# A change to a kernel

A Trainium2 kernel in raw Bass. Each change is traced through the code before it is run; then its result is given, and at the end why.

## The inputs

The reference program's inputs, by name, type and shape:

~~~text
L0_attn_a_hidden_states: float32 [2, 512, 512]
L0_attn_a_q_codes: int32 [512, 4096]
L0_attn_a_q_scales: float32 [4, 4096]
L0_attn_a_k_codes: int32 [512, 1024]
L0_attn_a_k_scales: float32 [4, 1024]
L0_attn_a_v_codes: int32 [512, 1024]
L0_attn_a_v_scales: float32 [4, 1024]
L0_attn_a_o_codes: int32 [4096, 512]
L0_attn_a_o_scales: float32 [32, 512]
L0_attn_b_Wq: float32 [512, 512]
L0_attn_b_Wk: float32 [512, 128]
L0_attn_b_Wv: float32 [512, 128]
L0_attn_b_Wo: float32 [512, 512]
L0_ffn_gate_w: float32 [8, 512]
L0_ffn_lora_A: float32 [8, 64, 512]
L0_ffn_lora_B: float32 [8, 512, 64]
~~~

## The kernel

This version passes the check below. Parts that the changes do not touch are left out, as marked.

~~~python
from contextlib import ExitStack
import numpy as np
import concourse.bass as bass
from concourse import mybir
F32 = mybir.dt.float32
F16 = mybir.dt.float16
BF16 = mybir.dt.bfloat16
I32 = mybir.dt.int32
U32 = mybir.dt.uint32
ALU = mybir.AluOpType
ACT = mybir.ActivationFunctionType
AX = mybir.AxisListType.X
P = 128
B, S, D = 2, 512, 512
TOK = B * S
NT = TOK // P
ST = S // P
KT = D // P
EPS = 1e-5
A_HEADS, KV_HEADS, A_HD = 32, 8, 128
GROUP = A_HEADS // KV_HEADS
B_HEADS, B_HD = 32, 16
B_ST = 4 * B_HD
B_VD = B_HD + 1
# ... lines 25 to 27 left out
PROJ_DN = 2.0 ** -18
# ... lines 29 to 31 left out
MASKED = -1e30
LOWEST = -3e38
TRI = 10 * P
P_BLOCKS = 20
P_STEP = 6
HI_AT = [15, 10, 5, 0]
LO_AT = [4, 3, 2, 1]
# ... lines 39 to 44 stand in the diff
FIRST_HIGH = ("k", "q0", "q1", "q3", "q2", "v")
FIRST_POOL = ("k", "q0", "q1", "q2", "v")
PROJ = [("k", 0), ("q", 0), ("q", 1), ("q", 2), ("q", 3), ("v", 0), ("k", 1), ("q", 4), ("q", 5), ("q", 6), ("v", 1),
        ("q", 7)]
PROJ_AT = {name: i for i, name in enumerate(PROJ)}
V_AT = [PROJ_AT["v", b] for b in range(B)]
ROT_AT = [i for i, (n, _) in enumerate(PROJ) if n != "v"]
ROT_OF = {idx: u for u, idx in enumerate(ROT_AT)}
# ... lines 53 to 63 left out
TAIL_BANK = {3: 6, 4: 5, 5: 1, 6: 6, 7: 4}
T_OFF = {0: 0, 1: S, 3: S + 3 * P, 2: 2 * S}
LN_BANK = {0: (0, 1, 0, 1, 6, 1, 6, 6), 2: (2, 3, 2, 3, 2, 3, 2, 3)}
XN_BANK = {1: (3, 2), 3: (4, 3)}
HALF = NT // 2
# ... lines 69 to 71 left out
CTX_BANK = 5
# ... lines 73 to 81 left out
STEP_AT = {step: i for i, step in enumerate(B_STEPS)}
# ... lines 83 to 91 left out
LOTS = (("lora_a", "gate", "lora_b"), ("b_q", "b_kv", "b_o"))
WEIGHTS = LOTS[0] + LOTS[1]
W_COLS = {"lora_a": KT * EXPERTS * RANK, "lora_b": KT * D, "b_q": KT * D, "b_kv": KT * 2 * KV_HEADS * B_HD,
          "b_o": KT * D, "gate": KT * EXPERTS}
# ... lines 96 to 105 left out
def ring_place(kind, k):
    return RING.index(("n", (kind, k)) if (kind, k) in AHEAD else (kind, k))
def ring_bank(kind, k, start=False):
    return 7 if start and (kind, k) == ("q", 1) else RING_BANKS[ring_place(kind, k) % 4]
def ring_holder(kind, k, place):
    i = ring_place(kind, k) - 4
    while i >= -28:
        held, back = RING[i % 28], i < 0
        before = held[0] in ("cc", "oo")
# ... lines 115 to 128 left out
def build(nc, t_in, out):
    ctx = ExitStack()
    with ctx:
        def sb(name, shape, dt):
            return ctx.enter_context(nc.sbuf_tensor(name, shape, dt))
        def sem(name):
            return ctx.enter_context(nc.semaphore(name))
        banks = ctx.enter_context(nc.psum_tensor("bank", [P, 8, 512], F32))
        bank = [banks[:, i] for i in range(8)]
        x = sb("x", [P, NT, D], F32)
        xt = sb("xt", [P, 2, KT, TOK], F16)
        xt_hi, xt_lo = xt[:, 0], xt[:, 1]
# ... lines 141 to 149 stand in the diff
        minus_half = sb("minus_half", [P, 1], F32)
        one = sb("one", [P, 1], F32)
        bn = sb("bn", [P, NT, 6], F32)
        mv = sb("mv", [P, NT, 2], F32)
        rstd = sb("rstd", [P, NT], F32)
        w_peak = sb("w_peak", [P, 1], F32)
# ... lines 156 to 161 left out
        for i, n in enumerate(LOTS[1]):
            c0 = sum(W_COLS[m] for m in LOTS[1][:i])
            w_hi[n] = bw_hi[:, c0:c0 + W_COLS[n]]
            w_lo[n] = bw_lo[:, c0:c0 + W_COLS[n]]
# ... lines 166 to 196 left out
        ocode = sa("ocode", [P, GROUP, D], I32)
        ocode_f = ocode[:].bitcast(F32)
        oscale = sa("oscale", [P, GROUP, D], F32)
# ... lines 200 to 205 left out
        cos_a = sa("cos_a", [P, S], F32)
        sin_a = sa("sin_a", [P, S], F32)
        wq_hi = sa("wq_hi", [P, KT, 512], F16)
        wq_lo = sa("wq_lo", [P, KT, 512], F16)
        wkv_hi = sa("wkv_hi", [P, 2, KT, P], F16)
        wkv_lo = sa("wkv_lo", [P, 2, KT, P], F16)
        wo_hi = sa("wo_hi", [P, 2, GROUP, D], F16)
        wo_lo = sa("wo_lo", [P, 2, GROUP, D], F16)
        rt1 = sa("rt1", [P, 2, S], F32)
# ... lines 215 to 220 stand in the diff
        ctx_lo = arena[:, 6144:8192].bitcast(F16).rearrange("p (s n) -> p s n", s=8)
        k_hi = arena[:, 8192:8704].bitcast(F16).rearrange("p (s n) -> p s n", s=B)
        k_lo = arena[:, 8704:9216].bitcast(F16).rearrange("p (s n) -> p s n", s=B)
        v_hi = arena[:, 9216:9728].bitcast(F16).rearrange("p (s n) -> p s n", s=B)
        v_lo = arena[:, 9728:10240].bitcast(F16).rearrange("p (s n) -> p s n", s=B)
# ... lines 226 to 234 left out
        bv = sb("bv", [P, NT, KV_HEADS * B_VD + P // GROUP - B_VD + 1], F32)
        ctx_b = sb("ctx_b", [P, NT, D], F32)
        hs = sb("hs", [P, 2, D], F32)
        mt = sb("mt", [P, 3, 2, D], F16)
# ... lines 239 to 257 left out
        rq1 = staged("rq1", [P, 2, D], F32)
        rq2 = staged("rq2", [P, 2, D], F32)
        rk1, rk2 = (hs[:, 1, c0:c0 + 2 * P].rearrange("p (i n) -> p i n", i=2) for c0 in (0, 2 * P))
# ... lines 261 to 264 left out
        rden_b = sb("rden_b", [P, ST, GROUP], F32)
# ... lines 266 to 272 left out
        def a_rows(i, s):
            bk, o = a_bank(i, s)
            return bank[bk][:, o:o + (i + 1) * P]
# ... lines 276 to 279 left out
        d_const, d_ident, d_scale, d_out = (sem(n) for n in ("d_const", "d_ident", "d_scale", "d_out"))
# ... lines 281 to 284 left out
        consts, chain, amaxq_done, redq, invq_done, eight_done, act_ready, top_done = (
            sem(n) for n in ("consts", "chain", "amaxq_done", "redq", "invq_done", "eight_done", "act_ready", "top_done"))
# ... lines 287 to 297 left out
        s_ps, smax_done, shift_done, exp_done, rsum_down, rden_done, phi_done, plo_done = (sem(n) for n in (
            "s_ps", "smax_done", "shift_done", "exp_done", "rsum_down", "rden_done", "phi_done", "plo_done"))
# ... lines 300 to 316 left out
        def load_codes(eng, n, j):
            if n == "kv":
                for i, m in enumerate(n):
                    eng.dma_start(kvcode[:, i], t_in[f"{m}_codes"][bass.ds(j, 1)].rearrange("o p g n -> (o p) g n")
                                  ).then_inc(d_code[n], 16)
            else:
                eng.dma_start({"q": qcode, "o": ocode}[n][:],
                              t_in[f"{n}_codes"][bass.ds(j, 1)].rearrange("o p g n -> (o p) g n")
                              ).then_inc(d_code[n], 16)
        def load_scales(eng, n, j):
            if n == "kv":
                for i, m in enumerate(n):
                    eng.dma_start(kvscale[:, i].rearrange("p g n -> p (g n)"),
                                  t_in[f"{m}_scales"][bass.ds(j * 512, 512)].partition_broadcast(P)).then_inc(d_wscale[n], 16)
            else:
                eng.dma_start({"q": qscale, "o": oscale}[n][:].rearrange("p g n -> p (g n)"),
                              t_in[f"{n}_scales"][bass.ds(j * 2048, 2048)].partition_broadcast(P)).then_inc(d_wscale[n], 16)
# ... lines 334 to 343 stand in the diff
            sp.dma_start(scn, t_in["scales"]).then_inc(d_scale, 16)
            sp.dma_start(ident[:], t_in["ident"]).then_inc(d_ident, 16)
            for t in range(ST):
                sp.dma_start(x[:, t], x_in[:, t]).then_inc(d_x[t], 16)
            load_codes(sp, "q", 0)
# ... lines 349 to 354 stand in the diff
            for dst, src in ((cos_b, "cos_b"), (sin_b, "sin_b")):
                sp.dma_start(dst[:], t_in[src]).then_inc(d_table, 16)
            sp.dma_start(sel_f[:], t_in["sel"]).then_inc(d_sel, 16)
            def turn_head(j, s, first):
                sp.wait_ge(plo_done, 32 * j + 4 * s + 4)
                if not (first and s < 2):
                    sp.wait_ge(ctx_ps, 8 * j + s - 1)
                sp.dma_start_transpose(p_turned[:, s % 2], p_row[:, s % 2].rearrange("p c n -> p (c n)")
# ... lines 363 to 366 left out
            def turn_rows(c, t):
                sp.wait_ge(xt_done, NT * c + t + 1)
                sp.dma_start_transpose(xt[:, :, :, t * P:(t + 1) * P].rearrange("p i k n -> p (i k) n"),
                                       rows[:, t % 2].rearrange("p i n -> p (i n)")).then_inc(d_rows[t % 2], 16)
            def turn_hidden(ph, t):
                place, _ = m_place(ph, t)
                sp.wait_ge(mt_done, 2 * NT * ph + t + 1)
                if t >= 3:
                    sp.wait_ge(y_ps, 2 * NT * ph + t - 2)
                elif ph:
                    sp.wait_ge(y_ps, 2 * NT * ph)
                sp.dma_start_transpose(mt[:, place].rearrange("p i (k n) -> p (i k) n", n=P),
# ... lines 379 to 383 left out
            def turn_queries(t):
                sp.wait_ge(bq_lo, t + 1)
                sp.dma_start_transpose(qt_b[:, :, t * P:(t + 1) * P], q_stack[:, t % 2]).then_inc(d_q[t % 2], 16)
            def turn_keys(t):
                sp.wait_ge(bk_lo, t + 1)
                sp.dma_start_transpose(kt_b[:, :, t * P:(t + 1) * P], k_stack[:, t % 2]).then_inc(d_k[t % 2], 16)
            def turn_max(q, c):
                sp.wait_ge(bsplit_done, 2 * q + c + 1)
                if q >= 2:
                    sp.wait_ge(d_mrows[c][q % 2], 32 * (q // 2))
                sp.dma_start_transpose(m_turned[:, q % 2, c].rearrange("p (i n) -> p i n", n=P),
                                       m_stack[:, q % 2, c].rearrange("p i n -> p (i n)")).then_inc(d_mturn[c], 16)
            def place_max(q, c):
                j, b = set_place(q)
                sp.wait_ge(d_mturn[c], 16 * (q + 1))
                for f in range(2):
                    two = slice(f * P // 2 + MAX_AT, f * P // 2 + MAX_AT + 2)
                    sp.dma_start(qt_b[two, 2 * j + c, b * S:(b + 1) * S], m_turned[two, q % 2, c]
                                 ).then_inc(d_mrows[c][q % 2], 16)
            sp.wait_ge(stacks_set, 2)
# ... lines 404 to 428 left out
                turn_rows(3, t)
            o_out = out.rearrange("b s d -> (b s) d").rearrange("(t p) d -> p t d", p=P)
            for t in range(3):
                turn_hidden(1, t)
            for t in range(NT):
# ... lines 434 to 441 stand in the diff
            pool.memset(one[:], 1.0).then_inc(consts, 1)
            pool.memset(ones_q[:], 1.0).then_inc(consts, 1)
# ... lines 444 to 449 stand in the diff
                pool.tensor_tensor(rstd[:, t:t + 1], mv[:, t, 1:2], minus_half[:], ALU.pow).then_inc(ln_rstd, 1)
            def dequant(n, code, scale, hi, lo):
                pool.tensor_tensor(hi, code, scale, ALU.mult).then_inc(whi, 1)
                pool.tensor_tensor(code, code, scale, ALU.mult).then_inc(w32_done, 1)
                pool.wait_ge(whi, n + 1)
# ... lines 455 to 461 left out
            def deq_q(j, h, n):
                pool.wait_ge(q_code, j)
                pool.wait_ge(d_wscale["q"], 16 * j + 16)
                c = slice(h * P, (h + 1) * P)
                dequant(n, qcode_f[:, :, c], qscale[:, :, c], wq_hi[:, :, c], wq_lo[:, :, c]).then_inc(q_w, 1)
            def deq_o(j, half, g, n):
                pool.wait_ge(o_code, j + 1)
                pool.wait_ge(d_wscale["o"], 16 * j + 16)
                dequant(n, ocode_f[:, g], oscale[:, g], wo_hi[:, half, g], wo_lo[:, half, g]).then_inc(o_w, 1)
            def rope_add(j, name):
                u = ROT_OF[PROJ_AT[name]]
                pool.wait_ge(proj_read, 12 * j + PROJ_AT[name] + 1)
                pool.tensor_tensor(rt1[:, u % 2], rt1[:, u % 2], rt2[:, u % 2], ALU.add).then_inc(rot_ready, 1)
            def rope_lo(j, name):
                u = ROT_OF[PROJ_AT[name]]
                kind, i = name
                hi, lo = (k_hi, k_lo) if kind == "k" else (q_hi, q_lo)
                pool.wait_ge(rothi_done, 10 * j + u + 1)
                pool.tensor_tensor(lo[:, i], rt1[:, u % 2], hi[:, i], ALU.subtract).then_inc(rot_done, 1)
            def group(j, half, first, last):
                n0 = 10 * j
                rope_add(j, ("q", 2))
                if first:
                    first_low("v")
                    rope_lo(j, ("q", 2))
                    deq_o(j, half, 0, n0)
                    deq_o(j, half, 1, n0 + 1)
                else:
                    deq_o(j, half, 0, n0)
                    rope_lo(j, ("q", 2))
                rope_add(j, ("q", 3))
                if not first:
                    deq_o(j, half, 1, n0 + 1)
                rope_lo(j, ("q", 3))
                if first:
                    deq_o(j, half, 2, n0 + 2)
                rope_add(j, ("k", 1))
                if not first:
                    deq_o(j, half, 2, n0 + 2)
                rope_lo(j, ("k", 1))
                rope_add(j, ("q", 4))
                if not first:
                    deq_o(j, half, 3, n0 + 3)
                rope_lo(j, ("q", 4))
                if first:
                    deq_o(j, half, 3, n0 + 3)
# ... lines 508 to 530 left out
            def first_place(name):
# ... lines 532 to 534 left out
                c = slice(int(name[1]) * P, (int(name[1]) + 1) * P)
# ... lines 536 to 553 left out
            first_product("q0")
            first_product("q1")
            first_low("q0")
# ... lines 557 to 579 left out
            def w_low(n, part, parts):
                pool.wait_ge(whi_done, WEIGHTS.index(n) + 1)
                w = W_COLS[n] // parts
                c = slice(part * w, (part + 1) * w)
# ... lines 584 to 632 left out
            twice = float(np.full(2, MAX_W, np.float16).view(np.float32)[0])
# ... lines 634 to 643 left out
            def queries_rot(t):
                i2 = t % 2
                pool.wait_ge(bq_mul, t + 1)
                pool.tensor_tensor(rq1[:, i2], rq1[:, i2], rq2[:, i2], ALU.add).then_inc(bq_rot, 1)
            def keys_rot(t):
                i2 = t % 2
                pool.wait_ge(bk_mul, t + 1)
                pool.tensor_tensor(rk1[:, i2], rk1[:, i2], rk2[:, i2], ALU.add).then_inc(bk_rot, 1)
# ... lines 652 to 671 left out
            def b_keep(q, kt, loads):
                pool.wait_ge(bexp, LOADS * q + loads)
                home = GROUP * ((q + 1) % 2)
                block = pt[:, home:home + GROUP, T_OFF[kt]:T_OFF[kt] + P]
                pool.affine_select(block, block, [[0, GROUP], [1, P]], ALU.is_ge, 0.0, base=0, channel_multiplier=-1).then_inc(bkept, 1)
# ... lines 677 to 703 left out
        def _(act):
            def ln_hi(c, t):
                act.wait_ge(xt_ps, NT * (c // 2) + t + 1)
                act.activation(xt_hi[:, :, t * P:(t + 1) * P],
                               bank[LN_BANK[c][t]][:].rearrange("p (k n) -> p k n", k=KT),
# ... lines 709 to 714 left out
            def codes(j, n, code, code_f, loaded, count, done):
                act.wait_ge(loaded, count)
                for i, m in enumerate(n):
                    c = QUANT.index(m)
                    src, dst = (code[:, i], code_f[:, i]) if n == "kv" else (code[:], code_f[:])
                    last = act.activation(dst.rearrange("p a b -> p (a b)"), src.rearrange("p a b -> p (a b)"),
                                          ACT.Identity, bias=eight_q[:, c:c + 1], scale=inv_q[:, c:c + 1])
                last.then_inc(done, 1)
            def first_codes(name):
                c = QUANT.index(name[0])
                if name in ("k", "v"):
                    i = 0 if name == "k" else 1
                    src, dst = kvcode[:, i], kvcode_f[:, i]
                    act.wait_ge(d_code["kv"], 32)
                else:
                    h = slice(int(name[1]) * P, (int(name[1]) + 1) * P)
                    src, dst = qcode[:, :, h], qcode_f[:, :, h]
                    act.wait_ge(d_code["q"], 16)
                act.activation(dst, src, ACT.Identity, bias=eight_q[:, c:c + 1], scale=inv_q[:, c:c + 1]
                               ).then_inc(code_first, 1)
            def first_high(name):
# ... lines 736 to 742 left out
                else:
                    h = slice(int(name[1]) * P, (int(name[1]) + 1) * P)
# ... lines 745 to 753 left out
            act.wait_ge(consts, 4)
# ... lines 755 to 759 left out
            first_codes("q0")
# ... lines 761 to 765 left out
            first_high("q0")
# ... lines 767 to 771 left out
            def rope_hi(j, name):
                u = ROT_OF[PROJ_AT[name]]
                kind, i = name
                act.wait_ge(rot_ready, 10 * j + u + 1)
                act.activation((k_hi if kind == "k" else q_hi)[:, i], rt1[:, u % 2], ACT.Copy).then_inc(rothi_done, 1)
            def v_high(j, b):
                act.wait_ge(proj_ps, 12 * j + V_AT[b] + 1)
                act.activation(v_hi[:, b], bank[ring_bank("v", b)][:], ACT.Copy, scale=PROJ_DN
# ... lines 780 to 790 left out
            def b_exps(q, which):
                home = GROUP * ((q + 1) % 2)
                for i in which:
# ... lines 794 to 800 left out
                    if i < 8:
                        f, part, c = i % 2, i // 2 % 2, i // 4
                        act.activation(pt[:, home + 2 * c + f, part * S:(part + 1) * S], ps, ACT.Exp,
                                       scale=c_score_b[:, 0:1]).then_inc(bexp, 1)
                    else:
                        f = i - 8
                        act.activation(pt[:, home + f:home + f + 3:2, 2 * S:TRI], ps.rearrange("p (c n) -> p c n", c=2),
# ... lines 808 to 819 left out
            def ctx_high(j, kind, s):
                act.wait_ge(ctx_ps, 8 * j + s + 1)
                act.activation(ctx_hi[:, s], bank[ring_bank(kind, s)][:], ACT.Copy, scale=1.0 / P_UP
                               ).then_inc(ctxhi_done, 1)
            def next_kv_q(j, last):
                act.wait_ge(kv_w, 2 * j + 2)
                act.wait_ge(q_w, 4 * j + 4)
                if last:
                    for n in LOTS[0]:
                        act.dma_start(raw[n], t_in[n]).then_inc(d_raw[0], 16)
# ... lines 830 to 833 left out
            def next_o(j, last):
                act.wait_ge(o_w, 4 * j + 4)
                if last:
                    for n in LOTS[1]:
                        act.dma_start(raw[n], t_in[n]).then_inc(d_raw[1], 16)
# ... lines 839 to 944 left out
            def gate_exp(ph, h):
                ts = slice(h * HALF, (h + 1) * HALF)
                act.wait_ge(dif_done, 2 * ph + h + 1)
                act.activation(ex[:, ts], dif[:, ts], ACT.Exp, scale=c_gate[:, 0:1]).then_inc(ex_done, 1)
# ... lines 949 to 1012 left out
        def _(pe):
            def three(out_ap, a_hi, a_lo, b_hi, b_lo, k, n, stop=True):
                pe.matmul(out_ap, a_hi, b_hi, start=(k == 0), stop=False)
                pe.matmul(out_ap, a_hi, b_lo, start=False, stop=False)
                return pe.matmul(out_ap, a_lo, b_hi, start=False, stop=(stop and k == n - 1))
            def ln_t(c, t):
                pe.wait_ge(xn_ready, NT * c + t + 1)
# ... lines 1020 to 1026 stand in the diff
                for _ in range(n):
                    pe.matmul(bank[k][:, 0:S - P], mask_w[:, 0:P], mask_w[:, 0:S - P], start=True, stop=True)
            pe.wait_ge(d_ident, 16)
            pe.wait_ge(amaxq_done, 4)
            pe.transpose(bank[2][0:4, 0:P], amax_q[:], ident[:]).then_inc(redq, 1)
            pe.wait_ge(consts, 4)
            pe.wait_ge(top_done, 4)
            pe.matmul(bank[3][:, 0:4], ones_q[:], diag_q[:], start=True, stop=True).then_inc(redq, 1)
            pe.wait_ge(consts, 5)
# ... lines 1036 to 1040 left out
            def ring_wait(j, kind, k, place):
                held = ring_holder(kind, k, place)
                if held is None or place == "start" and (kind, k) == ("q", 1):
# ... lines 1044 to 1053 left out
            def project(j, kind, s, place):
                o_ap = bank[ring_bank(kind, s, place == "start")]
                ring_wait(-1 if place == "start" else j - ((kind, s) in AHEAD), kind, s, place)
                b = s if kind != "q" else s // GROUP
                cols = slice(b * S, (b + 1) * S)
                if (kind, s) == ("k", 0):
                    pe.wait_ge(kv_w, 2 * j + 1)
                if (kind, s) == ("v", 0):
                    pe.wait_ge(kv_w, 2 * j + 2)
                if kind == "q" and b == 0:
                    pe.wait_ge(q_w, 4 * j + s + 1)
                if (kind, s) == ("q", 3) and place == "first":
                    pe.wait_ge(proj_read, PROJ_AT["q", 1] + 1)
                if (kind, s) == ("k", 1) and place == "first":
                    pe.wait_ge(xt_done, NT)
                if kind == "v":
                    for t in range(ST):
                        c0 = (b * ST + t) * P
                        for g in range(KT):
                            mm = three(o_ap[:, t * P:(t + 1) * P], xt_hi[:, g, c0:c0 + P], xt_lo[:, g, c0:c0 + P],
                                       wkv_hi[:, 1, g], wkv_lo[:, 1, g], g, KT)
                else:
                    for g in range(KT):
                        hd = slice(s % GROUP * P, (s % GROUP + 1) * P)
                        a_hi, a_lo = ((wkv_hi[:, 0, g], wkv_lo[:, 0, g]) if kind == "k" else
                                      (wq_hi[:, g, hd], wq_lo[:, g, hd]))
                        mm = three(o_ap[:], a_hi, a_lo, xt_hi[:, g, cols], xt_lo[:, g, cols], g, KT)
                mm.then_inc(proj_ps, 1)
            def scores(j, s, first, zeros_to=None):
                b = s // GROUP
# ... lines 1084 to 1089 left out
                for i in A_ORDER:
                    bk, o = a_bank(i, s)
                    w = (i + 1) * P
                    if i == 3 and not (first and s < 2):
                        pe.wait_ge(plo_done, 4 * (n - 1))
                    if i == 0 and zeros_to is not None:
                        keep_busy(zeros_to, 8)
                    if i == 0 and not (first and s == 0):
# ... lines 1098 to 1110 stand in the diff
                    pe.wait_ge(proj_read, 12 * j + V_AT[b] + 1)
                ring_wait(ring_j, kind, s, place)
                pe.wait_ge(d_turned[s % 2], 64 * j + 16 * (s // 2) + 16)
                o_bank = bank[ring_bank(kind, s)]
                for kt in range(ST):
                    n = ST - kt
                    o_ap = o_bank[:, kt * P:S]
                    hi_at, lo_at = 15 - LO_STEP * kt, ST - kt
                    hi = p_turned[:, s % 2, hi_at:hi_at + n]
                    lo = p_turned[:, s % 2, lo_at:lo_at + LO_STEP * (n - 1) + 1:LO_STEP]
                    vs = slice(kt * P, (kt + 1) * P)
                    pe.matmul(o_ap, v_hi[:, b, vs], hi, start=(kt == 0), stop=False)
                    pe.matmul(o_ap, v_hi[:, b, vs], lo, start=False, stop=False)
                    mm = pe.matmul(o_ap, v_lo[:, b, vs], hi, start=False, stop=(kt == ST - 1))
                mm.then_inc(ctx_ps, 1)
            def a_out(j, half, kind, t, ring_j, place):
                b = t // ST
                ring_wait(ring_j, kind, t, place)
                if t == 0:
                    pe.wait_ge(o_w, 4 * j + 4)
                pe.wait_ge(ctx_done, 8 * j + GROUP * (b + 1))
                ts = slice((t % ST) * P, (t % ST + 1) * P)
                for hh in range(GROUP):
                    mm = three(bank[ring_bank(kind, t)][:], ctx_hi[:, b * GROUP + hh, ts],
                               ctx_lo[:, b * GROUP + hh, ts], wo_hi[:, half, hh], wo_lo[:, half, hh], hh, GROUP)
                mm.then_inc(o_ps, 1)
            def tail_out(t, heads):
                j, b = KV_HEADS - 1, t // ST
                if t == 6:
                    pe.wait_ge(o_added, NT * j + 4)
                if t == 7:
                    pe.wait_ge(ctx_done, 8 * j + 8)
                pe.wait_ge(ctx_done, 8 * j + GROUP * b + heads[-1] + 1)
                ts = slice((t % ST) * P, (t % ST + 1) * P)
                for hh in heads:
                    mm = three(bank[TAIL_BANK[t]][:], ctx_hi[:, b * GROUP + hh, ts], ctx_lo[:, b * GROUP + hh, ts],
                               wo_hi[:, 1, hh], wo_lo[:, 1, hh], hh, GROUP)
                if heads[-1] == GROUP - 1:
                    mm.then_inc(o_ps, 1)
            def tail():
                j = KV_HEADS - 1
                a_pv(j, "cc", 6, KV_HEADS, "tail")
                pe.wait_ge(ctx_done, 8 * j + 6)
                tail_out(3, range(GROUP))
                pe.wait_ge(ctx_done, 8 * j + 7)
                tail_out(4, range(GROUP - 1))
                a_pv(j, "cc", 7, KV_HEADS, "tail")
                pe.wait_ge(plo_done, 4 * 8 * KV_HEADS)
                tail_out(5, range(GROUP - 1))
                tail_out(4, (GROUP - 1,))
                tail_out(5, (GROUP - 1,))
                tail_out(6, range(GROUP))
                tail_out(7, range(GROUP))
            def group(j, half, place):
# ... lines 1165 to 1168 left out
                a_out(j - 1, 1 - half, "oo", 3, j, place)
# ... lines 1170 to 1177 left out
                a_out(j - 1, 1 - half, "oo", 4, j, place)
# ... lines 1179 to 1181 left out
                a_out(j - 1, 1 - half, "oo", 5, j, place)
                a_out(j - 1, 1 - half, "oo", 6, j, place)
# ... lines 1184 to 1186 left out
                a_out(j - 1, 1 - half, "oo", 7, j, place)
# ... lines 1188 to 1199 left out
                a_out(j, half, "o", 0, j, place)
                if not last:
                    a_out(j, half, "o", 1, j, place)
# ... lines 1203 to 1206 left out
                if last:
                    a_out(j, half, "o", 1, j, place)
                a_out(j, half, "o", 2, j, place)
# ... lines 1210 to 1257 left out
            group(KV_HEADS - 1, 1, "last")
            tail()
            def turn(m, src, ready, count):
                pe.wait_ge(ready, count)
                if m >= NT + 2:
# ... lines 1263 to 1269 stand in the diff
                wl = w_lo[name][:].rearrange("p (k n) -> p k n", k=KT)
                place = m % 2
                if name == "lora_b":
                    place, landed = m_place(m // (2 * NT), m % NT)
                if first:
# ... lines 1275 to 1280 left out
                for k in range(0 if first else KT // 2, KT if last else KT // 2):
                    ks = slice(k * P, (k + 1) * P)
                    mm = three(bank[y_bank(m)][:], mt[:, place, 0, ks], mt[:, place, 1, ks], wh[:, k], wl[:, k], k, KT)
                if last:
                    mm.then_inc(y_ps, 1)
            def wide(out_ap, t, name, n, ks=range(KT)):
                wh = w_hi[name][:].rearrange("p (k n) -> p k n", k=KT)
                wl = w_lo[name][:].rearrange("p (k n) -> p k n", k=KT)
                ts = slice(t * P, (t + 1) * P)
                for k in ks:
                    mm = three(out_ap, xt_hi[:, k, ts], xt_lo[:, k, ts], wh[:, k], wl[:, k], k, KT)
                return mm
            def experts(ph):
# ... lines 1294 to 1298 left out
                for t in range(NT):
                    if t == NT - 1 and ph == 0:
                        pe.wait_ge(redw[1], 3)
                        pe.transpose(bank[PEAK_BANK][:, P:P + 3], w_peaks[0:3], ident[0:3, 0:3]).then_inc(redw[1], 1)
# ... lines 1303 to 1305 left out
                    if t == NT - 3 and ph == 0:
                        pe.wait_ge(amaxw_done[1], 3)
                        pe.transpose(bank[PEAK_BANK][0:3, 0:P], amax_w[:, 3:6], ident[:]).then_inc(redw[1], 1)
# ... lines 1309 to 1317 left out
                    wide(bank[t % 2][:], t, "lora_a", D).then_inc(h_ps, 1)
# ... lines 1319 to 1327 left out
            def b_mask(out_at):
                for n in range(2):
                    w = B_MASK_W + n * P
                    m = B_MASK + n * P // 2
                    for f in range(2):
                        rows = slice(f * P // 2, (f + 1) * P // 2)
                        mm = pe.matmul(out_at[f][:, n * P // 2:(n + 1) * P // 2], sel[rows, w:w + P],
                                       sel[rows, m:m + P // 2], start=False, stop=(n == 1))
                return mm
            def b_scores(q, c, i):
# ... lines 1338 to 1346 left out
                for pair, ti, o in pieces:
                    for f in range(2):
                        rows = slice(f * P // 2, (f + 1) * P // 2)
                        pe.matmul(bank[step_bank(at) + f][:, o:o + (ti + 1) * P],
                                  qt_b[rows, 2 * j + pair, b * S + ti * P:b * S + (ti + 1) * P],
                                  kt_b[rows, j, b * S:b * S + (ti + 1) * P], start=True, stop=False)
                    mm = b_mask([bank[step_bank(at) + f][:, o + ti * P:o + (ti + 1) * P] for f in range(2)])
                mm.then_inc(bs_ps, 1)
            def b_keys(q, step):
# ... lines 1356 to 1370 left out
                for c, kt, o in pieces:
                    for f in heads:
                        rows = slice(f * P // 2, (f + 1) * P // 2)
                        mm = pe.matmul(out_at[f][:, o:o + S - kt * P], kt_b[rows, j, b * S + kt * P:b * S + (kt + 1) * P],
                                       qt_b[rows, 2 * j + c, b * S + kt * P:(b + 1) * S], start=True, stop=True)
                mm.then_inc(bk_ps, 2)
            pe.wait_ge(wlo_done, 9 + 4 + 2)
            def project_q(t, first=True, last=True):
# ... lines 1379 to 1382 left out
                mm = wide(bank[t % 2][:], t, "b_q", D, range(0 if first else KT // 2, KT if last else KT // 2))
                if last:
                    mm.then_inc(bq_ps, 1)
# ... lines 1386 to 1422 left out
            def b_pv(quad, kt):
# ... lines 1424 to 1430 left out
                w = S - kt * P
                for hh in range(GROUP):
                    rows = slice(hh * P // GROUP, (hh + 1) * P // GROUP)
                    mm = pe.matmul(bank[CTX_BANK][rows, kt * P:S], bv[:, b * ST + kt, j * B_VD:j * B_VD + P // GROUP],
                                   pt[:, GROUP * ((quad + 1) % 2) + hh, T_OFF[kt]:T_OFF[kt] + w], start=(kt == 0),
                                   stop=(kt == ST - 1))
                if kt == ST - 1:
                    mm.then_inc(bctxt_ps, 1)
            def b_ctx_turn(quad):
# ... lines 1440 to 1447 left out
                for t in range(ST):
                    mm = pe.transpose(to[:, t * P:(t + 1) * P], hs[:, quad % 2, t * P:(t + 1) * P], ident[:])
                mm.then_inc(turned, 1)
# ... lines 1451 to 1520 left out
        def _(dve):
# ... lines 1522 to 1532 left out
            def ln_stats(c, t):
# ... lines 1534 to 1538 left out
                dve.tensor_scalar(mv[:, t, 1:2], mv[:, t, 1:2], EPS, None, ALU.add).then_inc(ln_stat, 1)
# ... lines 1540 to 1553 left out
            def ln_lo(c, t):
                dve.wait_ge(xthi_done, NT * c + t + 1)
                dve.scalar_tensor_tensor(out=xt_lo[:, :, t * P:(t + 1) * P],
                                         in0=bank[LN_BANK[c][t]][:].rearrange("p (k n) -> p k n", k=KT),
# ... lines 1558 to 1565 left out
            for i, n in enumerate(QUANT):
# ... lines 1567 to 1578 left out
            dve.tensor_scalar(diag_q[:], ident[0:4, 0:4], top_q[:, 0:1], None, ALU.mult).then_inc(top_done, 1)
# ... lines 1580 to 1608 left out
            last_head = slice(3 * P, 4 * P)
# ... lines 1610 to 1615 left out
            def rope(j, name):
# ... lines 1617 to 1622 left out
                ps = bank[ring_bank(*name, isinstance(j, int) and j == 0)]
                dve.tensor_tensor(rt2[0:h, u % 2], ps[h:P], sin_a[h:P], ALU.mult)
                dve.tensor_tensor(rt2[h:P, u % 2], ps[0:h], sin_a[0:h], ALU.mult)
                dve.tensor_tensor(rt1[:, u % 2], ps[:], cos_a[:], ALU.mult).then_inc(proj_read, 1)
            def v_low(j, b):
                dve.wait_ge(vhi_done, 2 * j + b + 1)
                dve.scalar_tensor_tensor(out=v_lo[:, b], in0=bank[ring_bank("v", b)][:], scalar=PROJ_DN,
                                         in1=v_hi[:, b], op0=ALU.mult, op1=ALU.subtract).then_inc(proj_read, 1)
            def a_max(j, s):
                n = 8 * j + s
# ... lines 1633 to 1642 stand in the diff
                dve.wait_ge(exp_done, 4 * n + 4)
                dve.tensor_scalar(rsum[:, s % 2], bank[3][:, SUMS_AT:SUMS_AT + ST], 1.0 / P_UP, None, ALU.mult
                                  ).then_inc(rsum_down, 1)
                dve.wait_ge(rsum_down, n + 1)
                dve.reciprocal(rden[:, s % 2], rsum[:, s % 2]).then_inc(rden_done, 1)
            def probs_low(j, s):
                n = 8 * j + s
                for k, i in enumerate(PROB_ORDER):
# ... lines 1651 to 1656 left out
            def ctx_low(j, kind, s):
                dve.wait_ge(ctxhi_done, 8 * j + s + 1)
                dve.scalar_tensor_tensor(out=ctx_lo[:, s], in0=bank[ring_bank(kind, s)][:], scalar=1.0 / P_UP,
                                         in1=ctx_hi[:, s], op0=ALU.mult, op1=ALU.subtract).then_inc(ctx_done, 1)
            def o_add(j, kind, t, last=False):
                bk = TAIL_BANK[t] if last and kind == "oo" else ring_bank(kind, t)
                dve.wait_ge(o_ps, NT * j + t + 1)
                dve.scalar_tensor_tensor(out=x[:, t], in0=bank[bk][:], scalar=c_out[:, 0:1],
                                         in1=x[:, t], op0=ALU.mult, op1=ALU.add).then_inc(o_added, 1)
# ... lines 1666 to 1673 left out
            def w_factors(lot):
                c = slice(3 * lot, 3 * lot + 3)
                power_of_two(pow_w, inv_w, c, redw[lot], invw_done[lot], bank[PEAK_BANK][:, P:P + 3] if lot else pow_w[:, c],
                             4 if lot else 1)
                p = {n: pow_w[:, i:i + 1] for i, n in enumerate(WEIGHTS)}
# ... lines 1679 to 1771 left out
                    o_add(j, "o", 1, True)
                    ctx_low(j, "cc", 6)
                o_add(j, "o", 2, last)
            dve.wait_ge(d_const, 16 * N_CONST)
            rope(0, ("k", 0))
# ... lines 1777 to 1782 stand in the diff
            dve.wait_ge(q_w, 3)
            dve.tensor_tensor(wq_lo[:, :, last_head], qcode_f[:, :, last_head], wq_hi[:, :, last_head], ALU.subtract
                              ).then_inc(q_w, 1)
            ln_stats(0, ST + 2)
            rope(0, ("q", 1))
# ... lines 1788 to 1827 left out
            def gate_choice(ph, h):
                ts = slice(h * HALF, (h + 1) * HALF)
                tiles = range(h * HALF, (h + 1) * HALF)
                dve.wait_ge(g_ps, NT * ph + (h + 1) * HALF)
                step(dve.tensor_copy(lg[:, ts], bank[GATE_BANK[ph][h]][:, 0:HALF * EXPERTS].rearrange(
# ... lines 1833 to 1836 left out
                dve.tensor_tensor(dif[:, ts], top[:, ts, 0:TOP_K], top[:, ts, 0:1].broadcast_to(pair),
# ... lines 1838 to 1841 left out
                step(dve.tensor_copy(topf[:, ts], topi[:, ts, 0:TOP_K]))
                step(dve.tensor_tensor(chosen[:, ts], iota_e[:].unsqueeze(1).unsqueeze(1).broadcast_to(all_e),
                                       topf[:, ts].unsqueeze(3).broadcast_to(all_e), ALU.is_equal))
            def gate_weights(ph, h):
                ts = slice(h * HALF, (h + 1) * HALF)
                dve.wait_ge(ex_done, 2 * ph + h + 1)
                step(dve.tensor_tensor(exs[:, ts], ex[:, ts, 0:1], ex[:, ts, 1:2], ALU.add))
                step(dve.reciprocal(exr[:, ts], exs[:, ts]))
                step(dve.tensor_tensor(wgt[:, ts], ex[:, ts], exr[:, ts].broadcast_to(pair), ALU.mult))
                step(dve.tensor_tensor(chosen[:, ts], chosen[:, ts], wgt[:, ts].unsqueeze(3).broadcast_to(all_e),
                                       ALU.mult))
                dve.tensor_tensor(wfull[:, ts], chosen[:, ts, 0], chosen[:, ts, 1], ALU.add).then_inc(wfull_done, 1)
# ... lines 1854 to 1862 left out
            def y_add(m, t, factor):
                dve.wait_ge(y_ps, m + 1)
                dve.scalar_tensor_tensor(out=x[:, t], in0=bank[y_bank(m)][:], scalar=factor[:, 0:1], in1=x[:, t],
                                         op0=ALU.mult, op1=ALU.add).then_inc(y_added, 1)
# ... lines 1867 to 1897 left out
            def rope_products(src, o1, o2, t):
                heads = src.shape[1] // B_HD
                cs = cos_b[:, t % ST].unsqueeze(1)
                s4 = src.rearrange("p (h a d) -> p h a d", a=2, d=H2)
# ... lines 1902 to 1905 left out
                return dve.tensor_tensor(o1.rearrange("p (h d) -> p h d", d=H2),
                                         src.rearrange("p (h d) -> p h d", d=H2),
                                         cs.broadcast_to([P, 2 * heads, H2]), ALU.mult)
            def b_ctx(quad):
# ... lines 1910 to 1918 left out
                ps = bank[k][:].rearrange("p (t h d) -> p t h d", t=ST, h=GROUP)
                dve.reciprocal(rden_b[:], ps[:, :, :, B_HD]).then_inc(brden, 1)
                dve.wait_ge(brden, quad + 1)
                dve.tensor_tensor(ctx_b[:, b * ST:(b + 1) * ST, j * GROUP * B_HD:(j + 1) * GROUP * B_HD].rearrange(
                                      "p t (h d) -> p t h d", d=B_HD),
                                  ps[:, :, :, 0:B_HD], rden_b[:].unsqueeze(3).broadcast_to([P, ST, GROUP, B_HD]),
# ... lines 1925 to 2020 left out
def constants():
    pos = np.arange(S, dtype=np.float32)
    inv = (np.float32(1.0) / np.float32(10000.0) ** (np.arange(0, A_HD, 2, dtype=np.float32) / np.float32(A_HD)))
    f = pos[:, None] * inv.astype(np.float32)[None, :]
    cos, sin = np.cos(f).T.astype(np.float32), np.sin(f).T.astype(np.float32)
    cos_a = np.concatenate([cos, cos]) * np.float32(PROJ_DN)
    sin_a = np.concatenate([sin, -sin]) * np.float32(PROJ_DN)
    theta, factor, hi, lo, ctx_len = 500000.0, 32.0, 4.0, 1.0, 1024
    idx = np.arange(0, B_HD, 2, dtype=np.float32) / np.float32(B_HD)
    freq = np.float32(1.0 / (2.0 * np.pi)) * (np.float32(theta) ** (-idx)).astype(np.float32)
    scaled = np.where(freq < lo / ctx_len, freq / np.float32(factor), freq)
    smooth = np.clip((ctx_len * freq - np.float32(lo)) / np.float32(hi - lo), 0.0, 1.0).astype(np.float32)
    mid = (1 - smooth) * (freq / np.float32(factor)) + smooth * freq
    freq = np.where((freq >= lo / ctx_len) & (freq <= hi / ctx_len), mid, scaled).astype(np.float32)
    phase = (np.float32(2.0 * np.pi) * pos)[:, None] * freq[None, :]
    table = lambda a: np.ascontiguousarray(
        (a.astype(np.float32) * np.float32(ROPE_DN_B)).reshape(ST, P, -1).transpose(1, 0, 2))
    sin_b = table(np.concatenate([-np.sin(phase), np.sin(phase)], axis=1)).reshape(P, ST, 2, B_HD // 2)
    i = np.arange(P)
    mask = np.where(i[None, :] <= i[:, None], 0.0, MASKED).astype(np.float32)
    eye, none = np.eye(64), np.zeros((64, 64))
    last = none.copy()
    last[63] = 1.0
    ahead = mask[:64, :64].astype(np.float64)
    weights = [[eye, none], [last, eye * (1.0 - last)]]
# ... lines 2046 to 2052 stand in the diff
    from concourse.bass_utils import run_bass_kernel_spmd
    a = {n: np.asarray(v) for n, v in inputs.items()}
    pre = "L0_attn_a_"
# ... lines 2056 to 2061 stand in the diff
        return w.reshape(KT, KV_HEADS, -1).transpose(1, 0, 2).reshape(-1)
    q, k = even_odd(a[pre + "q_codes"], A_HEADS), even_odd(a[pre + "k_codes"], KV_HEADS)
    qs, ks = even_odd(a[pre + "q_scales"], A_HEADS), even_odd(a[pre + "k_scales"], KV_HEADS)
    scales = [v.reshape(P, -1) for v in (scales_by_group(qs), scales_by_group(ks), scales_by_group(a[pre + "v_scales"]),
# ... lines 2066 to 2072 stand in the diff
        "v_scales": scales_by_group(a[pre + "v_scales"]), "o_scales": a[pre + "o_scales"].reshape(-1),
        "lora_a": tiles(lora_a.reshape(EXPERTS * RANK, D).T),
        "lora_b": tiles(lora_b.transpose(0, 2, 1).reshape(EXPERTS * RANK, D)),
        "b_q": tiles(a["L0_attn_b_Wq"]), "b_o": tiles(a["L0_attn_b_Wo"]),
        "b_kv": tiles(np.concatenate([a["L0_attn_b_Wk"], a["L0_attn_b_Wv"]], axis=1)),
        "gate": tiles(a["L0_ffn_gate_w"].T),
# ... lines 2079 to 2081 left out
    arrays = {f"in_{n}": np.ascontiguousarray(v) for n, v in arrays.items()}
    t_in = {n[3:]: nc.dram_tensor(n, v.shape, mybir.dt.from_np(v.dtype), kind="ExternalInput").ap()
            for n, v in arrays.items()}
    out = nc.dram_tensor("out", (B, S, D), F32, kind="ExternalOutput").ap()
    build(nc, t_in, out)
    r = run_bass_kernel_spmd(nc, [arrays], core_ids=[0])
    return r.results[0]["out"]
~~~

## The check

Each version is built for the chip and then run in the instruction-level simulator with its race detector on. The run must end, and the outputs must be finite and agree with the reference within bounds. A version can fail by a data race, a semaphore race, a deadlock, NaN or inf, wrong values, a read of memory that it has not written, or a refusal by the build. The simulator fills memory that was never written with NaN and refuses most reads of bytes that still belong to an earlier tile.

## Change 1, to the kernel above

~~~diff
--- before.py
+++ after.py
@@ -39,6 +39,7 @@
 LO_STEP = 5
 A_ORDER = (3, 0, 2, 1)
 PROB_ORDER = (0, 2, 1, 3)
+SWAPPED = (0, 1)
 A_BANK = {0: (2, 0), 2: (2, P), 1: (3, 0)}
 SUMS_AT = 2 * P
 FIRST_CODES = ("k", "q0", "q3", "q1", "q2", "v")
@@ -141,9 +142,9 @@
         xn = sb("xn", [P, 2, D], F32)
         rows = sb("rows", [P, 2, 2, D], F16)
         ident = sb("ident", [P, P], F32)
-        mask_f = sb("mask_f", [P, P], F32)
         mask_w = sb("mask_w", [P, S], BF16)
         mask_b = mask_w[:, S - P:S]
+        back_w = sb("back_w", [P, 2 * P], BF16)
         cos_b = sb("cos_b", [P, ST, B_HD // 2], F32)
         sin_b = sb("sin_b", [P, ST, 2, B_HD // 2], F32)
         iota_e = sb("iota_e", [P, EXPERTS], F32)
@@ -215,6 +216,7 @@
         rt2 = sa("rt2", [P, 2, S], F32)
         arena = sa("arena", [P, 10 * 1024], F32)
         scn = arena[:, 0:sum(QUANT_COLS.values())]
+        mask_f, back_f = arena[:, 4096:4096 + P], arena[:, 4096 + P:4096 + 2 * P]
         q_hi = arena[:, 0:2048].bitcast(F16).rearrange("p (s n) -> p s n", s=8)
         q_lo = arena[:, 2048:4096].bitcast(F16).rearrange("p (s n) -> p s n", s=8)
         ctx_hi = arena[:, 4096:6144].bitcast(F16).rearrange("p (s n) -> p s n", s=8)
@@ -334,10 +336,12 @@
         def m_place(ph, t):
             n = NT * ph + t
             return n % 3, 16 * (n // 3 + 1)
+        def in_order(a, t):
+            return a.rearrange("p (f n) -> p f n", f=2)[:, ::-1] if t % ST in SWAPPED else a
         def rows_landed(c, t):
             return 16 * (HALF * (c // 2) + t // 2 + 1)
         block = ctx.enter_context(nc.Block())
-        N_CONST = 3
+        N_CONST = 4
         @block.sync
         def _(sp):
             x_in = t_in["x"].rearrange("b s d -> (b s) d").rearrange("(t p) d -> p t d", p=P)
@@ -349,6 +353,7 @@
             load_scales(sp, "q", 0)
             for dst, src in ((cos_a, "cos_a"), (sin_a, "sin_a"), (mask_f, "mask")):
                 sp.dma_start(dst[:], t_in[src]).then_inc(d_const, 16)
+            sp.dma_start(back_f, t_in["mask_back"]).then_inc(d_const, 16)
             sp.dma_start(x[:, ST:NT, :], x_in[:, ST:NT, :]).then_inc(d_x[ST], 16)
             load_codes(sp, "o", 0)
             load_scales(sp, "o", 0)
@@ -434,8 +439,10 @@
                 if t + 3 < NT:
                     turn_hidden(1, t + 3)
                 sp.wait_ge(y_added, NT + B * ST + t + 1)
-                sp.dma_start(o_out[:, t, :], x[:, t, :]).then_inc(d_out, 16)
-            sp.wait_ge(d_out, 16 * NT)
+                for f in range(2):
+                    r = (1 - f if t % ST in SWAPPED else f) * P // 2
+                    sp.dma_start(o_out[f * P // 2:(f + 1) * P // 2, t, :], x[r:r + P // 2, t, :]).then_inc(d_out, 16)
+            sp.wait_ge(d_out, 2 * 16 * NT)
         @block.gpsimd
         def _(pool):
             pool.memset(minus_half[:], -0.5).then_inc(consts, 1)
@@ -444,6 +451,7 @@
             pool.iota(iota_e[:], pattern=[[1, EXPERTS]], base=0, channel_multiplier=0,
                       allow_small_or_imprecise_dtypes=True).then_inc(consts, 1)
             pool.memset(mask_w[:, 0:S - P], 0.0).then_inc(consts, 1)
+            pool.memset(back_w[:, 0:P], 0.0).then_inc(consts, 1)
             pool.wait_ge(consts, 4)
             def ln_rsqrt(c, t):
                 pool.wait_ge(ln_stat, 3 * (NT * c + t) + 3)
@@ -1020,7 +1028,7 @@
                 if t >= 2:
                     pe.wait_ge(xt_done, NT * c + t - (c > 0 or t != NT - 1))
                 for k in range(KT):
-                    mm = pe.transpose(bank[LN_BANK[c][t]][:, k * P:(k + 1) * P],
+                    mm = pe.transpose(in_order(bank[LN_BANK[c][t]][:, k * P:(k + 1) * P], t),
                                       xn[:, t % 2, k * P:(k + 1) * P], ident[:])
                 mm.then_inc(xt_ps, 1)
             def keep_busy(k, n):
@@ -1098,13 +1106,18 @@
                         pe.wait_ge(plo_done, 4 * (n - 1) + 2)
                     if i == 1 and not (first and s == 0):
                         pe.wait_ge(plo_done, 4 * (n - 1) + 3)
-                    o_ap = bank[bk][:, o:o + w]
-                    qs = slice(i * P, (i + 1) * P)
-                    pe.matmul(o_ap, q_hi[:, s, qs], k_hi[:, b, 0:w], start=True, stop=False)
-                    pe.matmul(o_ap, q_hi[:, s, qs], k_lo[:, b, 0:w], start=False, stop=False)
-                    mm = pe.matmul(o_ap, q_lo[:, s, qs], k_hi[:, b, 0:w], start=False, stop=True)
-                    if i != 0:
-                        mm.then_inc(s_ps, 1)
+                    if first and s == 0 and i in SWAPPED:
+                        for c0 in range(0, S, P):
+                            pe.matmul(bank[bk][:, c0:c0 + P], mask_w[:, 0:P], mask_w[:, 0:P], start=True, stop=True)
+                    halves = [(i * P + f * P // 2, (1 - f if i in SWAPPED else f) * P // 2, i * P + (f + 1) * P // 2)
+                              for f in range(2)]
+                    terms = ((q_hi, k_hi), (q_hi, k_lo), (q_lo, k_hi))
+                    for k, (qa, ka) in enumerate(terms):
+                        for q0, r0, keys in halves:
+                            mm = pe.matmul(bank[bk][r0:r0 + P // 2, o:o + keys], qa[:, s, q0:q0 + P // 2],
+                                           ka[:, b, 0:keys], start=(k == 0), stop=(k == len(terms) - 1))
+                            if i != 0 and k == len(terms) - 1:
+                                mm.then_inc(s_ps, 1)
             def a_pv(j, kind, s, ring_j, place):
                 b = s // GROUP
                 if s % GROUP == 0:
@@ -1263,7 +1276,7 @@
                     pe.wait_ge(mt_done, m - 1)
                 bk = bank[MT_BANK[m % 2]]
                 for k in range(KT):
-                    mm = pe.transpose(bk[:, k * P:(k + 1) * P], src[:, k * P:(k + 1) * P], ident[:])
+                    mm = pe.transpose(in_order(bk[:, k * P:(k + 1) * P], m), src[:, k * P:(k + 1) * P], ident[:])
                 mm.then_inc(mt_ps, 1)
             def second(m, name, first=True, last=True):
                 wh = w_hi[name][:].rearrange("p (k n) -> p k n", k=KT)
@@ -1633,10 +1646,11 @@
                 for c, i in enumerate(A_ORDER):
                     bk, o = a_bank(i, s)
                     if i != 2:
-                        dve.wait_ge(s_ps, 3 * n + {3: 1, 0: 2, 1: 3}[i])
+                        dve.wait_ge(s_ps, 6 * n + {3: 2, 0: 4, 1: 6}[i])
                     dve.nop(nofuse=True)
+                    mask = back_w[:, (1 - i) * P:2 * P] if i in SWAPPED else mask_w[:, S - (i + 1) * P:S]
                     dve.tensor_tensor_reduce(bank[bk][:, o:o + (i + 1) * P], bank[bk][:, o:o + (i + 1) * P],
-                                             mask_w[:, S - (i + 1) * P:S], 1.0, LOWEST, ALU.add, ALU.max,
+                                             mask, 1.0, LOWEST, ALU.add, ALU.max,
                                              smax[:, s % 2, c:c + 1]).then_inc(smax_done, 1)
             def row_factors(j, s):
                 n = 8 * j + s
@@ -1777,6 +1791,7 @@
             ln_factor(ST)
             ln_stats(0, ST + 1)
             dve.tensor_copy(mask_b, mask_f[:])
+            dve.tensor_copy(back_w[:, P:2 * P], back_f[:])
             rope(0, ("q", 0))
             ln_factor(ST + 1)
             dve.wait_ge(first_hi, FIRST_HIGH.index("q3") + 1)
@@ -2046,7 +2061,7 @@
     factors = [ahead, ahead + MASKED * last]
     half = np.concatenate([w for pair_ in weights for w in pair_] + factors, axis=1)
     sel = np.tile(half, (2, 1)).astype(np.float32)
-    return {"ident": np.eye(P, dtype=np.float32), "mask": mask, "cos_a": cos_a.astype(np.float32),
+    return {"ident": np.eye(P, dtype=np.float32), "mask": mask, "mask_back": np.concatenate([mask[P // 2:], mask[:P // 2]]), "cos_a": cos_a.astype(np.float32),
             "sin_a": sin_a.astype(np.float32), "cos_b": table(np.cos(phase)), "sin_b": sin_b, "sel": sel}
 def kernel(**inputs):
     import concourse.bacc as bacc
@@ -2056,6 +2071,11 @@
     tiles = lambda w: w.reshape(KT, P, -1).transpose(1, 0, 2).reshape(P, -1)
     def even_odd(w, heads):
         return w.reshape(-1, heads, A_HD // 2, 2).swapaxes(2, 3).reshape(w.shape)
+    def by_halves(v):
+        v = v.reshape(B, ST, 2, P // 2, D).copy()
+        for t in SWAPPED:
+            v[:, t] = v[:, t, ::-1]
+        return v.reshape(B, S, D)
     def by_group(w):
         return w.reshape(KT, P, KV_HEADS, -1).transpose(2, 1, 0, 3)
     def scales_by_group(w):
@@ -2066,7 +2086,7 @@
                                          a[pre + "o_scales"])]
     lora_a, lora_b = a["L0_ffn_lora_A"], a["L0_ffn_lora_B"]
     arrays = {
-        "x": a[pre + "hidden_states"], "scales": np.concatenate(scales, axis=1),
+        "x": by_halves(a[pre + "hidden_states"]), "scales": np.concatenate(scales, axis=1),
         "q_codes": by_group(q), "k_codes": by_group(k), "v_codes": by_group(a[pre + "v_codes"]),
         "o_codes": a[pre + "o_codes"].reshape(KV_HEADS, GROUP, P, D).transpose(0, 2, 1, 3),
         "q_scales": scales_by_group(qs), "k_scales": scales_by_group(ks),
~~~

### Trace

1. Hunks in order.
 - `SWAPPED = (0, 1)`: query tiles kept in half-swapped row order.
 - `mask_f` leaves its own tensor; `back_w` [P, 256] bf16 is added.
 - `mask_f`, `back_f` become arena columns 4096:4224 and 4224:4352.
 - `in_order` gives a [P, 2, 64] view with the halves reversed; `N_CONST` goes 3 to 4.
 - A fourth DMA increments `d_const`.
 - The output goes out as two 64-partition DMAs per tile, with `d_out` awaited at 256.
 - A sixth memset increments `consts`.
 - `ln_t` and `turn` transpose through `in_order`.
 - `scores`: zero matmuls once, then six half-matmuls per tile, with `s_ps` incremented twice per counted tile.
 - `a_max`: waits of 6n+2, 6n+4, 6n+6, and a mask chosen per tile.
 - DVE copies `back_f` to `back_w`.
 - Host: `mask_back` and `by_halves`.

2. Does the arena move collide? `scn` starts at column 0. The scales per partition are 16384/128 = 128 for q, 32 for k, 32 for v and 128 for o, so `scn` ends at 320. `q_hi` and `q_lo` end at 4096. `ctx_hi` is 4096:6144 and shares the bytes. Its first write is ACT's `ctx_high`, behind `ctx_ps`. That PV product needs probabilities, and those follow DVE's `a_max`, which DVE issues after both mask copies. The chain through `proj_read`, the projections and `s_ps` orders the overwrite after the reads.

3. Are the masks loaded before the copy? `dve.wait_ge(d_const, 16 * N_CONST)` now asks for 64, which is all four DMAs at 16 each. It stands before `rope(0, ("k", 0))`, and both copies come later. Only a full total is awaited, so a partial completion of one DMA cannot meet it early.

4. `consts`: the memsets of `minus_half`, `one` and `ones_q`, then the iota, then `mask_w` is the fifth, and `back_w` the sixth. PE's wait for 5 still means the `mask_w` memset. Who orders the sixth before DVE reads `back_w[:, 0:P]`? No wait names 6. However, the same Pool queue later issues `rope_add` and `rope_lo`, whose semaphores lead to the projections' rotated operands and then to scores. Pool completion of a later instruction needs every core to finish its share, and the Trainium skill's GPSIMD page has each core take its instructions in turn, so a later Pool increment covers the memset. `back_w[:, P:2P]` is written by DVE; `rope(0, ("q", 0))` follows with a `proj_read` increment that feeds Pool's rope, then PE's scores, then `s_ps` back to DVE. That is a semaphore path, not merely queue order.

5. Half-matmul shapes. For i=0, f=0: queries 0..63, output rows 64..127, keys 64. For f=1: queries 64..127, rows 0..63, keys 128. For i=1 the keys are 192 and 256. For i=3: rows 0..63 with 448 keys, rows 64..127 with 512. Output starts of 0 and 64 fit column tiles, M is 64, and N never exceeds 512.

6. Written bits: f=0 and f=1 occupy different quadrant pairs, so each `start=(k == 0)` clears only its own half. The later k terms accumulate over the same columns of the same quadrants. In bank 2, i=2 at columns 128:512 starts after all terms of i=0 are issued, and PE matmuls complete in program order; only bits are cleared, so the data of i=0 stays.

7. DVE still reads all (i+1)*128 columns, while the early half leaves its last 64 unwritten. Could those be NaN? Bank 2: with `first and s == 0` and i=0, the four zero matmuls cover columns 0:512 on 128 partitions, which also covers i=2. Bank 3: the same at i=1, before the sums of that head exist. Those matmuls use `mask_w[:, 0:P]`, zero after PE's `consts` 5.

8. Tile 3 gets no zeroing. Its bank comes from `a_bank`, whose lines are left out. Waiving the wait for s below 2 suggests two alternating banks. Banks 0 and 1 are filled in all 512 columns by `ln_t(0, t)`, since the printed `LN_BANK[0]` starts 0, 1, 0, 1. If they are the banks, the stale values are finite and -1e30 drowns them.

9. Does stale data grow? DVE writes the masked sum in place, so an unwritten column gains -1e30: at n=0 it is about -1e30. That is above LOWEST and inside fp32, and exp gives 0. Every row keeps at least its diagonal key, so its maximum is real.

10. `s_ps`: i=3 brings the count to 6n+2, i=0 adds none, i=2 brings it to 6n+4, i=1 to 6n+6. DVE asks 2 for i=3, 4 for i=0 (i=2 needs no further wait) and 6 for i=1. For n=0 these are 2, 4, 6; for n=63, 380, 382, 384. Bank 2 is read only after the last write of i=2, so no PE/DVE bank collision appears. For the next head the kept `plo_done` waits of +2 and +3 guard banks 2 and 3.

11. Row orders. The input tiles 0 and 1 are swapped by `by_halves`; numpy copies the overlapping assignment. The transposed columns pass through the reversed view, so xt for c=0 and c=2 is in true order, and the q, k, v and rope tables match. Score rows for i in {0, 1} are put back in swapped order, so ctx columns and `a_out` rows match x. `mask_back` row 0 is mask row 64, which fits. `turn_rows` and `turn_hidden` stay in x order, and the FFN is per token.

12. `turn` reverses ctx_b, which is in true order, to x order. Its guard `m >= NT + 2` suggests m = 8 + t, so m % 4 = t % 4; the calls are left out. The output sends x rows 64..127 to rows 0..63 for swapped tiles and back. `d_out` reaches 2 × 16 × 8 = 256, as awaited.

13. Is the reversed transpose output legal? Its steps are -64 (count 2) and 1 (count 64), all within the partition row and the bank, 128 elements as in the identity. fp32 transposes write whole words, so the two-byte pairing does not arise. The Trainium skill does not say whether the slicing with `::-1` is accepted by the builder; nothing printed refuses it.

14. No fault follows from the printed lines. The riskiest access is DVE's read of unwritten score columns; the zero matmuls under `if first and s == 0 and i in SWAPPED` close it for banks 2 and 3, and the LN transposes probably do for tile 3. The remaining doubt is the negative-step view. A pass is forecast.

Verdict before the run: it passes the check (chance of passing: 73 in 100).

### Result

The version passed the check. It also gave the right result on a Trainium2 chip.

## Why change 1 passed

A near version was refused by the build:

~~~text
AssertionError: matmul: the stationary operand (lhsT) lowers to [[20480, 128], [-64, 2], [1, 64]], which must be a [K, M] pattern with exactly one free dimension (got 3 dims including the partition dim); slice or rearrange lhsT so its free dims merge (the compiler back end: "RHS AP can only have one free dimension")
  line 1268, in _: first_group()
  line 1256, in first_group: a_out(0, 0, "o", 0, 0, "first")
  line 1149, in a_out: mm = three(bank[ring_bank(kind, t)][:], in_order(ctx_hi, b * GROUP + hh, t),
  line 1021, in three: pe.matmul(out_ap, a_hi, b_hi, start=(k == 0), stop=False)
~~~

From that version to this one (the hunks that bear on the fault; 8 others are left out):

~~~diff
--- before.py
+++ after.py
@@ -337,8 +337,10 @@
             n = NT * ph + t
             return n % 3, 16 * (n // 3 + 1)
+        def in_order(a, t):
+            return a.rearrange("p (f n) -> p f n", f=2)[:, ::-1] if t % ST in SWAPPED else a
         def rows_landed(c, t):
             return 16 * (HALF * (c // 2) + t // 2 + 1)
         block = ctx.enter_context(nc.Block())
-        N_CONST = 5
+        N_CONST = 4
         @block.sync
         def _(sp):
@@ -440,6 +440,8 @@
                     turn_hidden(1, t + 3)
                 sp.wait_ge(y_added, NT + B * ST + t + 1)
-                sp.dma_start(o_out[:, t, :], x[:, t, :]).then_inc(d_out, 16)
-            sp.wait_ge(d_out, 16 * NT)
+                for f in range(2):
+                    r = (1 - f if t % ST in SWAPPED else f) * P // 2
+                    sp.dma_start(o_out[f * P // 2:(f + 1) * P // 2, t, :], x[r:r + P // 2, t, :]).then_inc(d_out, 16)
+            sp.wait_ge(d_out, 2 * 16 * NT)
         @block.gpsimd
         def _(pool):
@@ -1027,5 +1029,5 @@
                     pe.wait_ge(xt_done, NT * c + t - (c > 0 or t != NT - 1))
                 for k in range(KT):
-                    mm = pe.transpose(bank[LN_BANK[c][t]][:, k * P:(k + 1) * P],
+                    mm = pe.transpose(in_order(bank[LN_BANK[c][t]][:, k * P:(k + 1) * P], t),
                                       xn[:, t % 2, k * P:(k + 1) * P], ident[:])
                 mm.then_inc(xt_ps, 1)
@@ -1137,7 +1137,4 @@
                     mm = pe.matmul(o_ap, v_lo[:, b, vs], hi, start=False, stop=(kt == ST - 1))
                 mm.then_inc(ctx_ps, 1)
-            def in_order(a, s, t):
-                cols = a[:, s, (t % ST) * P:(t % ST + 1) * P]
-                return cols.rearrange("p (f n) -> p f n", f=2)[:, ::-1] if t % ST in SWAPPED else cols
             def a_out(j, half, kind, t, ring_j, place):
                 b = t // ST
@@ -1146,7 +1143,8 @@
                     pe.wait_ge(o_w, 4 * j + 4)
                 pe.wait_ge(ctx_done, 8 * j + GROUP * (b + 1))
+                ts = slice((t % ST) * P, (t % ST + 1) * P)
                 for hh in range(GROUP):
-                    mm = three(bank[ring_bank(kind, t)][:], in_order(ctx_hi, b * GROUP + hh, t),
-                               in_order(ctx_lo, b * GROUP + hh, t), wo_hi[:, half, hh], wo_lo[:, half, hh], hh, GROUP)
+                    mm = three(bank[ring_bank(kind, t)][:], ctx_hi[:, b * GROUP + hh, ts],
+                               ctx_lo[:, b * GROUP + hh, ts], wo_hi[:, half, hh], wo_lo[:, half, hh], hh, GROUP)
                 mm.then_inc(o_ps, 1)
             def tail_out(t, heads):
@@ -1157,6 +1155,7 @@
                     pe.wait_ge(ctx_done, 8 * j + 8)
                 pe.wait_ge(ctx_done, 8 * j + GROUP * b + heads[-1] + 1)
+                ts = slice((t % ST) * P, (t % ST + 1) * P)
                 for hh in heads:
-                    mm = three(bank[TAIL_BANK[t]][:], in_order(ctx_hi, b * GROUP + hh, t), in_order(ctx_lo, b * GROUP + hh, t),
+                    mm = three(bank[TAIL_BANK[t]][:], ctx_hi[:, b * GROUP + hh, ts], ctx_lo[:, b * GROUP + hh, ts],
                                wo_hi[:, 1, hh], wo_lo[:, 1, hh], hh, GROUP)
                 if heads[-1] == GROUP - 1:
@@ -1278,5 +1277,5 @@
                 bk = bank[MT_BANK[m % 2]]
                 for k in range(KT):
-                    mm = pe.transpose(bk[:, k * P:(k + 1) * P], src[:, k * P:(k + 1) * P], ident[:])
+                    mm = pe.transpose(in_order(bk[:, k * P:(k + 1) * P], m), src[:, k * P:(k + 1) * P], ident[:])
                 mm.then_inc(mt_ps, 1)
             def second(m, name, first=True, last=True):
@@ -2073,4 +2072,9 @@
     def even_odd(w, heads):
         return w.reshape(-1, heads, A_HD // 2, 2).swapaxes(2, 3).reshape(w.shape)
+    def by_halves(v):
+        v = v.reshape(B, ST, 2, P // 2, D).copy()
+        for t in SWAPPED:
+            v[:, t] = v[:, t, ::-1]
+        return v.reshape(B, S, D)
     def by_group(w):
         return w.reshape(KT, P, KV_HEADS, -1).transpose(2, 1, 0, 3)
@@ -2083,5 +2087,5 @@
     lora_a, lora_b = a["L0_ffn_lora_A"], a["L0_ffn_lora_B"]
     arrays = {
-        "x": a[pre + "hidden_states"], "scales": np.concatenate(scales, axis=1),
+        "x": by_halves(a[pre + "hidden_states"]), "scales": np.concatenate(scales, axis=1),
         "q_codes": by_group(q), "k_codes": by_group(k), "v_codes": by_group(a[pre + "v_codes"]),
         "o_codes": a[pre + "o_codes"].reshape(KV_HEADS, GROUP, P, D).transpose(0, 2, 1, 3),
~~~

The half-swapped score rows make the A-attention context columns of tiles 0 and 1 half-swapped too, so some operand must absorb the order. The near version kept `x` in true order and reversed the stationary operand: `three(bank[ring_bank(kind, t)][:], in_order(ctx_hi, b * GROUP + hh, t),`. That view lowers to `[[20480, 128], [-64, 2], [1, 64]]`, and the build refused it. The deciding rule comes from the message: lhsT must be a [K, M] pattern with exactly one free dimension.

The passing version takes the plain slice `ctx_hi[:, b * GROUP + hh, ts]` in `a_out` and `tail_out`, and lets `x` carry the swap. `by_halves` swaps the input. `in_order` puts `xt` and the transposes of `turn` into or out of true order through the PSUM output of `pe.transpose`. Two output DMAs per tile restore the rows. The new score operands obey the rule as well: `qa[:, s, q0:q0 + P // 2]` is a contiguous run of 64. The -64 step survives only on the transpose output, which the build accepted.

Unwritten masked columns were the other risk. Four zero matmuls each cover bank 2 and bank 3 before the first head's halves in that bank, and the s_ps waits of 6n+2, 6n+4 and 6n+6 match two increments for each of tiles 3, 2 and 1.

The trace in hindsight. The forecast was right. Step 11 carried it: it followed the row order through `by_halves`, the transposes and `a_out`. Step 13 found the risky view but left its legality open, and no step put the one-free-dimension rule to the stationary operands.

Step 1 is false in "A sixth memset increments `consts`": `back_w` is the fifth memset and the sixth increment, since the fourth is an iota, as step 4 itself lists.

Step 8 guessed the tile-3 banks, as `a_bank` is left out. Step 12 guessed m = 8 + t from left-out calls, and step 4's "No wait names 6" reaches printed lines only. The result settles that the reversed transpose output is accepted and that the stale columns did no harm; which banks hold tile 3 stays unseen.

To carry over. When a change reorders rows by a reversed or split view, check which matmul operand carries it: the builder refused such a view as lhsT (more than one free dimension) but accepted it as the PSUM output of a transpose. Then follow the new row order through input, residual and output.
